# A change to a kernel

A Trainium2 kernel in raw Bass. Each change is traced through the code before it is run; then its result is given, and at the end why.

## The inputs

From the reference program:

~~~python
kernel_name = 'mk_seq_postln_d2_jaxref_r8_9af5e7'
~~~

The reference program's inputs, by name, type and shape:

~~~text
L0_attn_x: float32 [8, 256, 128]
L0_attn_Wq: float32 [128, 128]
L0_attn_Wk: float32 [128, 128]
L0_attn_Wv: float32 [128, 128]
L0_attn_Wo: float32 [128, 128]
L0_ffn_base_W: float32 [128, 128]
L0_ffn_base_b: float32 [128]
L0_ffn_shared_A: float32 [16, 128]
L0_ffn_shared_B: float32 [128, 16]
L0_ffn_routed_A: float32 [6, 16, 128]
L0_ffn_routed_B: float32 [6, 128, 16]
L0_ffn_router_W: float32 [6, 128]
L0_ffn_router_b: float32 [6]
L1_attn_w_qkv: float32 [384, 128]
L1_attn_w_conv1: float32 [128]
L1_ffn_w_gate: float32 [352, 128]
L1_ffn_w_up: float32 [352, 128]
L1_ffn_w_down: float32 [128, 352]
~~~

## The kernel

This version passes the check below. Parts that the changes do not touch are left out, as marked.

~~~python
from contextlib import ExitStack
import concourse.bass as bass
from concourse import mybir
F32 = mybir.dt.float32
I32 = mybir.dt.int32
ALU = mybir.AluOpType
ACT = mybir.ActivationFunctionType
AX_X = mybir.AxisListType.X
P = 128
MM = 512
FP4_BLOCK = 16
FP4_TOP = 6.0
# ... lines 13 to 16 left out
RSQRT_K, RSQRT_M = 0.703952253, 2.38924456
LN_EPS = 1e-5
def seq_layers(nc: bass.Bass, x_in, Wq, Wk, Wv, Wo, base_W, base_b, shared_A, shared_B, routed_A, routed_B,
               router_W, router_b, w_qkv, w_conv1, w_gate, w_up, w_down, out):
    B, S, D = x_in.shape
    TB = S // P
    NT = B * TB
    HEADS = 16
    HD = D // HEADS
    E, R, _ = routed_A.shape
    ER = E * R
    INNER = w_gate.shape[0]
    NB_X = D // FP4_BLOCK
    NB_H = INNER // FP4_BLOCK
    CH = [P, P, INNER - 2 * P]
    HALF_B, HALF_T = B // 2, NT // 2
    HALVES = 2
    QT = MM // D
    NQ = NT // QT
    UNITS = B
    assert D == P and TB == 2 and NT == 16 and E * R == 96 and QT == 4
    with ExitStack() as ctx:
        def sb(name, shape, dt=F32):
            return ctx.enter_context(nc.sbuf_tensor(name, shape, dt))
# ... lines 41 to 43 left out
        bank = [psum[:, i, :] for i in range(8)]
        ident = sb("ident", [P, P])
        cent = sb("cent", [P, P])
        head_mask = sb("head_mask", [P, D])
        batch_rows = sb("batch_rows", [HALF_B, HALF_B, P])
# ... lines 49 to 54 left out
        wqkv = sb("wqkv", [P, 3, D]); wconv = sb("wconv", [P, 1])
# ... lines 56 to 59 left out
        wagent = sb("wagent", [P, 1]); wk2T = sb("wk2T", [P, D]); wv2C = sb("wv2C", [P, D])
# ... lines 61 to 66 left out
        junk = sb("junk", [P, 2 * QT, D])
        ss = sb("ss", [P, 4, NT]); var = sb("var", [P, 4, NT])
        rs = sb("rs", [P, 4, NT]); rs_a = sb("rs_a", [P, NT]); rs_b = sb("rs_b", [P, NT])
        lg = sb("lg", [P, NT, E]); lmax = sb("lmax", [P, NT]); le = sb("le", [P, NT, E]); ld_ = sb("ldiff", [P, NT, E])
# ... lines 71 to 86 stand in the diff
        x_R = x2T[:, :, :].rearrange("p t d -> p (t d)"); x_t = sb("x_t", [P, GX]); x_q = sb("x_q", [P, NT * D])
        xqT = sb("xqT", [P, NT, P])
        HN = TB * INNER
        NBU = TB * NB_H
        sil = sb("sil", [P, 2, HN]); h = sb("h", [P, 2, HN])
        h_am = sb("h_am", [P, 2, NBU]); h_s = sb("h_s", [P, 2, NBU]); h_r = sb("h_r", [P, 2, NBU])
# ... lines 93 to 99 stand in the diff
                 "y1_ps ss1 x1 x1T_ps x1T_sb hr_ps lg lge hw hwT_ps hwT_sb y2_ps ss2 x2 x2T_ps x2T_sb "
                 "agent_ps agent agx_ps agx krow_ps krow_m krow_e kprob kT_ps kT vq_ps vq sc_ps sc srow_ps srow_m srow_e sprob "
                 "sT_ps sT ux_ps ux vrow_ps vrow vb_ps y3 ss3 x3 "
                 "x_n x_R x_c x_q xqT_ps xqT_sb gu_ps sil h h_n h_R h_c h_q hqT_ps hqT_sb y4_ps y4_sb ss4 x4 stored").split()
# ... lines 104 to 108 left out
        def _(sp):
            for k in range(HALVES):
                b0 = k * HALF_B
                sp.dma_start(x0[:, k * HALF_T:(k + 1) * HALF_T, :].rearrange("p (b j) d -> p b j d", j=TB),
                             tok(x_in)[:, b0:b0 + HALF_B]).then_inc(s[f"ld_x{k}"], 16)
                if k == 0:
                    for i, w in enumerate((w_gate, w_up)):
                        sp.dma_start(wgu[:, 3 * i:3 * i + 2, :],
                                     w[0:2 * P, :].rearrange("(c p) d -> p c d", p=P)).then_inc(s["ld_gate"], 16)
                        sp.dma_start(wgu[0:CH[2], 3 * i + 2, :], w[2 * P:INNER, :]).then_inc(s["ld_gate"], 16)
            sp.dma_start(wqkv[:, :, :], w_qkv.rearrange("(c p) d -> p c d", p=P)).then_inc(s["ld_agent"], 16)
            sp.dma_start(wconv[:, :], w_conv1.rearrange("(p a) -> p a", a=1)).then_inc(s["ld_agent"], 16)
            sp.dma_start(wdn[:, :], w_down).then_inc(s["ld_down"], 16)
            for g in range(NQ):
                sp.wait_ge(s["x4"], g + 1)
                sp.dma_start(tok(out)[:, 2 * g:2 * g + 2],
                             x4[:, g * QT:(g + 1) * QT, :].rearrange("p (b j) d -> p b j d", j=TB)).then_inc(s["stored"], 16)
            sp.wait_ge(s["stored"], 16 * NQ)
        @block.gpsimd
        def _(pool):
            pool.memset(ident[:, :], 0.0).then_inc(s["ident_z"], 1)
            pool.wait_ge(s["ident_z"], 1)
            pool.affine_select(out=ident[:, :], in_=ident[:, :], compare_op=ALU.not_equal, fill=1.0, base=0,
                               pattern=[[-1, P]], channel_multiplier=1).then_inc(s["ident"], 1)
            pool.wait_ge(s["ident"], 1)
            pool.tensor_scalar(cent[:, :], ident[:, :], 1.0, -1.0 / D, ALU.mult, ALU.add).then_inc(s["cent"], 1)
            pool.wait_ge(s["cent"], 1)
            pool.memset(wgu[CH[2]:P, 2:6:3, :], 0.0).then_inc(s["pads"], 1)
            pool.wait_ge(s["pads"], 1)
            pool.memset(head_mask[:, :], 1.0).then_inc(s["mask"], 1)
            pool.wait_ge(s["mask"], 1)
            pool.affine_select(out=head_mask[:, :], in_=head_mask[:, :], compare_op=ALU.is_ge, fill=0.0, base=0,
                               pattern=[[-HD, HEADS], [0, HD]], channel_multiplier=1).then_inc(s["mask"], 1)
            pool.wait_ge(s["mask"], 2)
            pool.affine_select(out=head_mask[:, :], in_=head_mask[:, :], compare_op=ALU.is_ge, fill=0.0, base=HD - 1,
                               pattern=[[HD, HEADS], [0, HD]], channel_multiplier=-1).then_inc(s["mask"], 1)
            pool.dma_start(rbias[:, :], router_b.rearrange("(a e) -> a e", a=1).to_broadcast([P, E])).then_inc(s["ld_rb"], 16)
            pool.wait_ge(s["mask"], 3)
            pool.memset(batch_rows[:, :, :], 0.0).then_inc(s["batch_rows"], 1)
            pool.wait_ge(s["batch_rows"], 1)
            pool.affine_select(out=batch_rows[:, :, :], in_=batch_rows[:, :, :], compare_op=ALU.not_equal, fill=1.0,
                               base=0, pattern=[[-1, HALF_B], [0, P]], channel_multiplier=1).then_inc(s["batch_rows"], 1)
            pool.wait_ge(s["batch_rows"], 2)
            pool.memset(hwT[ER:ER + 1, :, :], 1.0).then_inc(s["ones"], 1)
            def blocks(ap):
                return ap.rearrange("p (b k) -> p b k", k=FP4_BLOCK)
            def fp4_value(q, scale, dst, done):
                pool.tensor_tensor(blocks(dst), blocks(q), scale.unsqueeze(2).to_broadcast([P, scale.shape[1], FP4_BLOCK]),
                                   ALU.mult).then_inc(s[done], 1)
            pool.wait_ge(s["ones"], 1)
            pool.wait_ge(s["wgu_c"], 1)
            fp4_value(w_n[:, 0:6 * D], w_s[:, 0:nbw], w_q[:, 0:6 * D], "wgu_q")
# ... lines 161 to 176 stand in the diff
                return b[:, n * w:(n + 1) * w]
            def transposes(b, src, q):
                for i in range(QT):
                    m = pe.transpose(cols(b, i), src[:, q * QT + i, :], ident[:, :])
                return m
            def attn_weights():
                pe.wait_ge(s["ident"], 1)
                pe.wait_ge(s["ld_attn"], 64)
                pe.transpose(cols(bank[7], 0), wq[:, :], ident[:, :])
                pe.transpose(cols(bank[7], 1), wk[:, :], ident[:, :])
                pe.wait_ge(s["cent"], 1)
                pe.matmul(cols(bank[7], 2), wo[:, :], cent[:, :], start=True, stop=True).then_inc(s["w1_ps"], 1)
# ... lines 189 to 195 left out
            def x0_transposes(q):
                if q == 0:
                    pe.wait_ge(s["ident"], 1)
# ... lines 199 to 207 left out
            def scores(k):
                pe.wait_ge(s["gq_sb"], k + 1)
                b0 = k * HALF_B
# ... lines 211 to 242 left out
            def x1_transposes(k):
                for q in (2 * k, 2 * k + 1):
# ... lines 245 to 247 left out
                    else:
                        pe.wait_ge(s["x1T_sb"], q - 1)
                    transposes(bank[q % 2], x1, q).then_inc(s["x1T_ps"], 1)
            def experts_in(k):
                for q in (2 * k, 2 * k + 1):
                    pe.wait_ge(s["x1T_sb"], q + 1)
                    for i in range(QT):
# ... lines 255 to 263 stand in the diff
                        m = pe.transpose(bank[q % 2][0:ER, i * P:(i + 1) * P], hw[:, q * QT + i, :], ident[:, :])
                    m.then_inc(s["hwT_ps"], 1)
            def ffn_out(k):
                pe.wait_ge(s["ones"], 1)
                pe.wait_ge(s["hw"], 2 * k + 2)
                for q in (2 * k, 2 * k + 1):
                    for i in range(QT):
                        t = q * QT + i
                        y = cols(bank[2 + 4 * k + q % 2], i)
                        pe.matmul(y, x1T[:, t, :], weff[:, :], start=True, stop=False)
                        if i == 0:
                            pe.wait_ge(s["hwT_sb"], q + 1)
                        m = pe.matmul(y, hwT[:, t, :], wrbC[:, :], start=False, stop=True)
                    m.then_inc(s["y2_ps"], 1)
            def agent_weights():
                pe.wait_ge(s["ld_agent"], 32)
# ... lines 280 to 282 left out
                pe.matmul(bank[5][:, 2 * D:3 * D], wqkv[:, 2, :], cent[:, :], start=True, stop=True).then_inc(s["w3_ps"], 1)
# ... lines 284 to 290 left out
            def down_weights():
                pe.wait_ge(s["wd_q"], 1)
                pe.wait_ge(s["wgu_sb"], 2)
                for c in range(3):
                    m = pe.matmul(bank[5][0:CH[c], c * D:(c + 1) * D], w_q[:, 6 * D + c * P:6 * D + c * P + CH[c]], cent[:, :],
                                  start=True, stop=True)
                m.then_inc(s["wd_ps"], 1)
# ... lines 298 to 374 stand in the diff
                if u:
                    pe.wait_ge(s["h"], u)
                else:
                    pe.wait_ge(s["x2T_sb"], 4)
                for j in range(TB):
                    for i in range(2):
                        m = pe.matmul(bank[2 * j + i][:, 0:INNER], xqT[:, u * TB + j, :], wguT[:, i, :], start=True, stop=True)
                m.then_inc(s["gu_ps"], 1)
            def down(u):
# ... lines 384 to 398 stand in the diff
                    pe.wait_ge(s["hqT_sb"], TB * u + j + 1)
                    for c in range(3):
                        m = pe.matmul(y, hqT[0:CH[c], u % 2, j, c, :], wdC[0:CH[c], c, :], start=False, stop=(c == 2))
                m.then_inc(s["y4_ps"], 1)
# ... lines 403 to 421 left out
            x1_transposes(0)
            experts_in(0)
            x1_transposes(1)
# ... lines 425 to 468 stand in the diff
                act.dma_start(d[:, :], w).then_inc(s["ld_attn"], 16)
            act.dma_start(wbase[:, :], base_W).then_inc(s["ld_ffn"], 16)
            act.dma_start(wsa[:, :], shared_A).then_inc(s["ld_ffn"], 16)
            act.dma_start(wsb[:, :], shared_B).then_inc(s["ld_ffn"], 16)
            act.dma_start(wra[0:ER, :], routed_A.rearrange("e r i -> (e r) i")).then_inc(s["ld_ffn"], 16)
            act.dma_start(wra[ER:ER + E, :], router_W).then_inc(s["ld_ffn"], 16)
            act.dma_start(wrb[:, 0:ER].rearrange("o (e r) -> o e r", e=E), routed_B.rearrange("e o r -> o e r")).then_inc(s["ld_ffn"], 16)
            act.dma_start(wrb[:, ER:ER + 1], base_b.rearrange("(o a) -> o a", a=1)).then_inc(s["ld_ffn"], 16)
            def copy(o, i, done):
                act.activation(o, i, ACT.Copy).then_inc(s[done], 1)
            def flat(t, lo, n):
                return t[:, lo:lo + n, :].rearrange("p t d -> p (t d)")
# ... lines 481 to 489 left out
            def heads_exp(k):
                act.wait_ge(s["zd"], k + 1)
                b0 = k * HALF_B
                act.activation(zc[:, b0:b0 + HALF_B, :], zc[:, b0:b0 + HALF_B, :], ACT.Exp,
                               scale=float(HD) ** -0.5).then_inc(s["ze"], 1)
# ... lines 495 to 497 left out
            def squares(layer, q, y_of, ready, done, before=None):
                act.wait_ge(s[ready], q + 1)
                if q >= 2:
                    act.wait_ge(s[done], q - 1)
                elif before:
                    act.wait_ge(s[before], NQ - 1 + q)
                for i in range(QT):
                    t = q * QT + i
                    m = act.activation(junk[:, q % 2 * QT + i, :], y_of(t), ACT.Square, accum_out=ss[:, layer, t:t + 1])
                m.then_inc(s[done], 1)
            def y_tile(t):
                q = t // QT
                return bank[2 + 4 * (q // 2) + q % 2][:, (t % QT) * D:(t % QT + 1) * D]
            def groups(k):
                return (2 * k, 2 * k + 1)
# ... lines 513 to 515 left out
            def router_exp(k):
                act.wait_ge(s["lg"], k + 1)
                t0 = k * HALF_T
                act.activation(le[:, t0:t0 + HALF_T, :], ld_[:, t0:t0 + HALF_T, :], ACT.Exp).then_inc(s["lge"], 1)
            def hwT_copy(q):
                act.wait_ge(s["hwT_ps"], q + 1)
                copy(hwT[0:ER, q * QT:(q + 1) * QT, :].rearrange("p t d -> p (t d)"), bank[q % 2][0:ER, :], "hwT_sb")
            def x2T_copy(q):
                act.wait_ge(s["x2T_ps"], q + 1)
                copy(flat(x2T, q * QT, QT), bank[q % 2], "x2T_sb")
# ... lines 526 to 565 stand in the diff
                    act.wait_ge(s["h"], u - 1)
                act.activation(sil[:, u % 2, :].rearrange("p (j n) -> p j n", j=TB), psum[:, 0:2 * TB:2, 0:INNER],
                               ACT.Silu).then_inc(s["sil"], 1)
            def h_abs(u):
                act.wait_ge(s["h_n"], u + 1)
                act.activation(h_R[:, u % 2, :], h_n[:, u % 2, :], ACT.Abs, scale=MAGIC).then_inc(s["h_R"], 1)
# ... lines 572 to 578 left out
            def result(u):
                act.wait_ge(s["y4_ps"], u + 1)
                copy(flat(y4, u * TB, TB), bank[7][:, 0:TB * D], "y4_sb")
                if u >= QT:
                    act.wait_ge(s["ss4"], u - QT + 1)
                elif u == 0:
                    act.wait_ge(s["ss3"], NQ)
# ... lines 586 to 588 left out
                m.then_inc(s["ss4"], 1)
# ... lines 590 to 602 left out
            act.activation(w_R[:, 0:6 * D], w_n[:, 0:6 * D], ACT.Abs, scale=MAGIC).then_inc(s["wgu_R"], 1)
# ... lines 604 to 620 left out
            act.activation(w_R[:, 6 * D:], w_n[:, 6 * D:], ACT.Abs, scale=MAGIC).then_inc(s["wd_R"], 1)
# ... lines 622 to 624 left out
            for q in range(NQ):
                x1T_copy(q)
            router_exp(0)
            hwT_copy(0)
            hwT_copy(1)
# ... lines 630 to 688 stand in the diff
            def link(ins):
                steps[0] += 1
                ins.then_inc(s["dve_step"], 1)
                dve.wait_ge(s["dve_step"], steps[0])
# ... lines 693 to 700 left out
            def fp4_norm(src, inv, dst, done):
                dve.scalar_tensor_tensor(out=blocks(dst), in0=blocks(src), scalar=TIE_DOWN, in1=each(inv),
                                         op0=ALU.mult, op1=ALU.mult).then_inc(s[done], 1)
            def fp4_sum(a, n, t):
                link(dve.scalar_tensor_tensor(out=t, in0=a, scalar=MAGIC_FLOOR, in1=n, op0=ALU.max, op1=ALU.add))
            def fp4_code(a, t, q, done):
# ... lines 707 to 720 stand in the diff
                return b[:, :].rearrange("p (t d) -> p t d", d=D)
            def normalise(layer, q, src, dst, done):
                dve.tensor_tensor(dst[:, q * QT:(q + 1) * QT, :], src, over_features(rs[:, layer, q * QT:(q + 1) * QT]),
                                  ALU.mult).then_inc(s[done], 1)
# ... lines 725 to 728 left out
            def gate_up_first():
                dve.wait_ge(s["ld_gate"], 64)
                dve.wait_ge(s["pads"], 1)
# ... lines 732 to 738 left out
            def down_first():
                dve.wait_ge(s["ld_down"], 16)
                fp4_scale(wdn[:, :], w_am[:, nbw:], w_s[:, nbw:], w_r[:, nbw:])
                fp4_norm(wdn[:, :], w_r[:, nbw:], w_n[:, WN:], "wd_n")
            def down_second():
                dve.wait_ge(s["wd_R"], 1)
                fp4_sum(w_R[:, WN:], w_n[:, WN:], w_t[:, WN:])
                fp4_code(w_R[:, WN:], w_t[:, WN:], w_n[:, WN:], "wd_c")
            def heads(k):
                b0 = k * HALF_B
# ... lines 749 to 760 left out
            def heads_end(k):
                b0 = k * HALF_B
# ... lines 763 to 771 left out
            def attn_map(k):
                b0 = k * HALF_B
# ... lines 774 to 777 left out
            def norm(layer, k, src, dst, squares, done):
                dve.wait_ge(s[squares], 2 * k + 2)
                rsqrt(layer, k * HALF_T, HALF_T)
                for q in (2 * k, 2 * k + 1):
                    normalise(layer, q, src(q), dst, done)
            def router(k):
                t0 = k * HALF_T
# ... lines 785 to 811 left out
                for q in (2 * k, 2 * k + 1):
                    for i in range(QT):
                        t = q * QT + i
                        m = dve.tensor_tensor(hw[:, t, :].rearrange("p (e r) -> p e r", r=R),
# ... lines 816 to 843 stand in the diff
                return t[:, g * GX:(g + 1) * GX]
            def input_first(g):
                src = x3[:, g * QT:(g + 1) * QT, :].rearrange("p t d -> p (t d)")
                n = QT * NB_X
                dve.wait_ge(s["x3"], g + 1)
                fp4_scale(src, x_am[:, g * n:(g + 1) * n], x_s[:, g * n:(g + 1) * n], x_r[:, g * n:(g + 1) * n])
                fp4_norm(src, x_r[:, g * n:(g + 1) * n], xf(x_n, g), "x_n")
# ... lines 851 to 860 stand in the diff
                dve.tensor_tensor(h[:, i, :].rearrange("p (j n) -> p j n", j=TB), sil[:, i, :].rearrange("p (j n) -> p j n", j=TB),
                                  psum[:, 1:2 * TB:2, 0:INNER], ALU.mult).then_inc(s["h"], 1)
                dve.wait_ge(s["h"], u + 1)
                if u >= 2:
                    dve.wait_ge(s["h_q"], u - 1)
                fp4_scale(h[:, i, :], h_am[:, i, :], h_s[:, i, :], h_r[:, i, :])
                fp4_norm(h[:, i, :], h_r[:, i, :], h_n[:, i, :], "h_n")
# ... lines 868 to 880 stand in the diff
            heads(1)
            heads_end(0)
            heads_end(1)
            gate_up_code()
            attn_map(0)
            attn_map(1)
# ... lines 887 to 928 stand in the diff
def kernel(**inputs):
    import numpy as _np
    import concourse.bacc as _bacc
# ... lines 932 to 944 left out
~~~

## The check

Each version is built for the chip and then run in the instruction-level simulator with its race detector on. The run must end, and the outputs must be finite and agree with the reference within bounds. A version can fail by a data race, a semaphore race, a deadlock, NaN or inf, wrong values, a read of memory that it has not written, or a refusal by the build. The simulator fills memory that was never written with NaN and refuses most reads of bytes that still belong to an earlier tile.

## Change 1, to the kernel above

~~~diff
--- before.py
+++ after.py
@@ -71,16 +71,16 @@
         beat = sb("beat", [P, NT, E, E - 1]); rank = sb("rank", [P, NT, E]); top = sb("top", [P, NT, E])
         lsum = sb("lsum", [P, NT]); tsum = sb("tsum", [P, NT]); den = sb("den", [P, NT]); rden = sb("rden", [P, NT])
         gatew = sb("gatew", [P, NT, E]); hw = sb("hw", [P, NT, ER]); hwT = sb("hwT", [ER + 1, NT, P])
-        agent = sb("agent", [P, NT]); agx = sb("agx", [P, HALVES, HALF_B]); krow = sb("krow", [HALF_B, D]); kmax = sb("kmax", [HALF_B, 1])
-        ksum = sb("ksum", [HALF_B, 1]); krec = sb("krec", [HALF_B, 1]); kprob = sb("kprob", [HALF_B, D]); kT = sb("kT", [P, HALF_B])
-        vq = sb("vq", [P, HALF_B]); sc = sb("sc", [P, HALF_T]); srow = sb("srow", [HALF_B, TB * P]); smax = sb("smax", [HALF_B, 1])
-        ssum = sb("ssum", [HALF_B, 1]); srec = sb("srec", [HALF_B, 1]); sprob = sb("sprob", [HALF_B, TB, P]); sT = sb("sT", [P, TB, HALF_B])
-        ux = sb("ux", [P, HALF_B]); vrow = sb("vrow", [HALF_B, D])
+        agent = sb("agent", [P, NT]); agx = sb("agx", [P, HALVES, HALF_B]); krow = sb("krow", [HALF_B, HALVES, D]); kmax = sb("kmax", [HALF_B, HALVES])
+        ksum = sb("ksum", [HALF_B, HALVES]); krec = sb("krec", [HALF_B, HALVES]); kprob = sb("kprob", [HALF_B, HALVES, D]); kT = sb("kT", [P, HALVES, HALF_B])
+        vq = sb("vq", [P, HALVES, HALF_B]); sc = sb("sc", [P, HALVES, HALF_T]); srow = sb("srow", [HALF_B, HALVES, TB * P]); smax = sb("smax", [HALF_B, HALVES])
+        ssum = sb("ssum", [HALF_B, HALVES]); srec = sb("srec", [HALF_B, HALVES]); sprob = sb("sprob", [HALF_B, HALVES, TB, P]); sT = sb("sT", [P, HALVES, TB, HALF_B])
+        ux = sb("ux", [P, HALVES, HALF_B]); vrow = sb("vrow", [HALF_B, HALVES, D])
         y3 = x1
         nbw, nbd = 6 * NB_X, NB_H
         w_am = sb("w_am", [P, nbw + nbd]); w_s = sb("w_s", [P, nbw + nbd]); w_r = sb("w_r", [P, nbw + nbd])
         w_n = sb("w_n", [P, 6 * D + INNER]); w_R = sb("w_R", [P, 6 * D + INNER]); w_t = sb("w_t", [P, 6 * D + INNER])
-        w_q = sb("w_q", [P, 6 * D + INNER])
+        w_q = w_t
         GX = QT * D
         x_am = sb("x_am", [P, NT * NB_X]); x_s = sb("x_s", [P, NT * NB_X]); x_r = sb("x_r", [P, NT * NB_X])
         x_n = x0T[:, :, :].rearrange("p t d -> p (t d)")
@@ -93,7 +93,9 @@
         h_n = sb("h_n", [P, 2, HN]); h_R = sb("h_R", [P, 2, HN]); h_t = sb("h_t", [P, HN]); h_q = sb("h_q", [P, 2, HN])
         hqT = sb("hqT", [P, 2, TB, 3, P])
         y4, x4 = x1T, x0
-        names = ("ld_x0 ld_x1 ld_attn ld_gate ld_down ld_ffn ld_rb ld_agent ident_z ident cent mask batch_rows pads ones "
+        chain_bank = (bank[4], bank[7])
+        LN_STEP = {(2, 0): 1, (2, 1): 1, (2, 2): 2, (2, 3): 2, (3, 0): 3, (3, 1): 3, (3, 2): 4, (3, 3): 5}
+        names = ("rs ld_x0 ld_x1 ld_attn ld_gate ld_down ld_ffn ld_rb ld_agent ident_z ident cent mask batch_rows pads ones "
                  "dve_step act_step "
                  "w1_ps w1_sb w2_ps w2a_sb w2b_ps w2_sb w3_ps w3_sb wgu_n wgu_R wgu_c wgu_q wgu_ps wgu_sb wd_n wd_R wd_c wd_q wd_ps wd_sb "
                  "gram_ps gram_sb x0T_ps x0T_sb gq_ps gq_sb z_ps z_read zd ze attn avT_ps avT_sb mix_ps mix "
@@ -161,16 +163,27 @@
             pool.wait_ge(s["wd_c"], 1)
             pool.wait_ge(s["wgu_q"], 1)
             fp4_value(w_n[:, 6 * D:], w_s[:, nbw:], w_q[:, 6 * D:], "wd_q")
-            for u in range(UNITS):
+            before = [("wd_q", 1)]
+            def input_value(g):
+                n = QT * NB_X
+                pool.wait_ge(s["x_c"], g + 1)
+                pool.wait_ge(s[before[0][0]], before[0][1])
+                fp4_value(x_n[:, g * GX:(g + 1) * GX], x_s[:, g * n:(g + 1) * n], x_q[:, g * GX:(g + 1) * GX], "x_q")
+                before[0] = ("x_q", g + 1)
+            def hidden_value(u):
                 i = u % 2
                 pool.wait_ge(s["h_c"], u + 1)
-                if u == 0:
-                    pool.wait_ge(s["wd_q"], 1)
-                else:
-                    pool.wait_ge(s["h_q"], u)
+                pool.wait_ge(s[before[0][0]], before[0][1])
                 if u >= 2:
                     pool.wait_ge(s["hqT_ps"], TB * (u - 1))
                 fp4_value(h_n[:, i, :], h_s[:, i, :], h_q[:, i, :], "h_q")
+                before[0] = ("h_q", u + 1)
+            input_value(0)
+            input_value(1)
+            for k in range(1, UNITS + 1):
+                hidden_value(k - 1)
+                if k in (1, 3):
+                    input_value(k // 2 + 2)
         @block.tensor
         def _(pe):
             def cols(b, n, w=D):
@@ -255,9 +268,10 @@
                         m = pe.matmul(cols(bank[2 + 4 * k + q % 2], i, ER + E), x1T[:, q * QT + i, :], wraT[:, :], start=True, stop=True)
                     m.then_inc(s["hr_ps"], 1)
             def hw_transposes(k):
-                pe.wait_ge(s["x1T_sb"], 4)
-                if k == 1:
-                    pe.wait_ge(s["x2T_sb"], 2)
+                if k == 0:
+                    pe.wait_ge(s["x1T_sb"], 4)
+                else:
+                    pe.wait_ge(s["hwT_sb"], 2)
                 for q in (2 * k, 2 * k + 1):
                     pe.wait_ge(s["hw"], q + 1)
                     for i in range(QT):
@@ -298,77 +312,72 @@
             def x2_transposes(k):
                 for q in (2 * k, 2 * k + 1):
                     pe.wait_ge(s["x2"], q + 1)
-                    pe.wait_ge(s["hwT_sb"], 2 * k + 2)
+                    pe.wait_ge(s["hwT_sb"] if k == 0 else s["x2T_sb"], 4 if k == 0 else q - 1)
                     transposes(bank[q % 2], x2, q).then_inc(s["x2T_ps"], 1)
             def of(k):
                 return range(k * HALF_T, (k + 1) * HALF_T)
-            A = bank[4]
             def agents(k):
                 pe.wait_ge(s["x2T_sb"], 2 * k + 2)
-                if k:
-                    pe.wait_ge(s["y3"], 2)
-                else:
+                if k == 0:
                     pe.wait_ge(s["wgu_sb"], 2)
                 for t in of(k):
-                    m = pe.matmul(A[:, t % HALF_T:t % HALF_T + 1], x2T[:, t, :], wagent[:, :], start=True, stop=True)
+                    m = pe.matmul(chain_bank[k][:, t % HALF_T:t % HALF_T + 1], x2T[:, t, :], wagent[:, :], start=True, stop=True)
                 m.then_inc(s["agent_ps"], 1)
             def agent_sums(k):
                 pe.wait_ge(s["agent"], k + 1)
                 for t in of(k):
                     b = t // TB % HALF_B
-                    m = pe.matmul(A[:, b:b + 1], x2[:, t, :], agent[:, t:t + 1], start=(t % TB == 0), stop=(t % TB == TB - 1))
+                    m = pe.matmul(chain_bank[k][:, b:b + 1], x2[:, t, :], agent[:, t:t + 1], start=(t % TB == 0), stop=(t % TB == TB - 1))
                 m.then_inc(s["agx_ps"], 1)
             def key_row(k):
                 pe.wait_ge(s["agx"], k + 1)
-                pe.matmul(A[0:HALF_B, 0:D], agx[:, k, :], wk2T[:, :], start=True, stop=True).then_inc(s["krow_ps"], 1)
+                pe.matmul(chain_bank[k][0:HALF_B, 0:D], agx[:, k, :], wk2T[:, :], start=True, stop=True).then_inc(s["krow_ps"], 1)
             def key_column(k):
                 pe.wait_ge(s["kprob"], k + 1)
-                pe.transpose(A[:, 0:HALF_B], kprob[:, :], ident[0:HALF_B, 0:HALF_B]).then_inc(s["kT_ps"], 1)
+                pe.transpose(chain_bank[k][:, 0:HALF_B], kprob[:, k, :], ident[0:HALF_B, 0:HALF_B]).then_inc(s["kT_ps"], 1)
             def value_query(k):
                 pe.wait_ge(s["kT"], k + 1)
-                pe.matmul(A[:, 0:HALF_B], wqkv[:, 2, :], kT[:, :], start=True, stop=True).then_inc(s["vq_ps"], 1)
+                pe.matmul(chain_bank[k][:, 0:HALF_B], wqkv[:, 2, :], kT[:, k, :], start=True, stop=True).then_inc(s["vq_ps"], 1)
             def token_scores(k):
                 pe.wait_ge(s["vq"], k + 1)
                 for t in of(k):
                     b = t // TB % HALF_B
-                    m = pe.matmul(A[:, t % HALF_T:t % HALF_T + 1], x2T[:, t, :], vq[:, b:b + 1], start=True, stop=True)
+                    m = pe.matmul(chain_bank[k][:, t % HALF_T:t % HALF_T + 1], x2T[:, t, :], vq[:, k, b:b + 1], start=True, stop=True)
                 m.then_inc(s["sc_ps"], 1)
             def score_rows(k):
                 pe.wait_ge(s["sc"], k + 1)
                 for j in range(TB):
-                    m = pe.transpose(A[0:HALF_B, j * P:(j + 1) * P], sc[:, j:HALF_T:TB], ident[:, :])
+                    m = pe.transpose(chain_bank[k][0:HALF_B, j * P:(j + 1) * P], sc[:, k, j:HALF_T:TB], ident[:, :])
                 m.then_inc(s["srow_ps"], 1)
             def score_columns(k):
                 pe.wait_ge(s["sprob"], k + 1)
                 for j in range(TB):
-                    m = pe.transpose(A[:, j * HALF_B:(j + 1) * HALF_B], sprob[:, j, :], ident[0:HALF_B, 0:HALF_B])
+                    m = pe.transpose(chain_bank[k][:, j * HALF_B:(j + 1) * HALF_B], sprob[:, k, j, :], ident[0:HALF_B, 0:HALF_B])
                 m.then_inc(s["sT_ps"], 1)
             def token_sums(k):
                 pe.wait_ge(s["sT"], k + 1)
                 for t in of(k):
                     b = t // TB % HALF_B
-                    m = pe.matmul(A[:, b:b + 1], x2[:, t, :], sT[:, t % TB, b:b + 1], start=(t % TB == 0), stop=(t % TB == TB - 1))
+                    m = pe.matmul(chain_bank[k][:, b:b + 1], x2[:, t, :], sT[:, k, t % TB, b:b + 1], start=(t % TB == 0), stop=(t % TB == TB - 1))
                 m.then_inc(s["ux_ps"], 1)
             def value_rows(k):
                 pe.wait_ge(s["ux"], k + 1)
-                pe.matmul(A[0:HALF_B, 0:D], ux[:, :], wv2C[:, :], start=True, stop=True).then_inc(s["vrow_ps"], 1)
+                pe.matmul(chain_bank[k][0:HALF_B, 0:D], ux[:, k, :], wv2C[:, :], start=True, stop=True).then_inc(s["vrow_ps"], 1)
             def spread_rows(k):
                 pe.wait_ge(s["vrow"], k + 1)
                 pe.wait_ge(s["batch_rows"], 2)
                 for b in range(HALF_B):
-                    m = pe.matmul(cols(A, b), batch_rows[:, b, :], vrow[:, :], start=True, stop=True)
+                    m = pe.matmul(cols(chain_bank[k], b), batch_rows[:, b, :], vrow[:, k, :], start=True, stop=True)
                 m.then_inc(s["vb_ps"], 1)
             def input_transposes(g):
                 pe.wait_ge(s["x_q"], g + 1)
                 if g == 0:
-                    pe.wait_ge(s["wd_sb"], 1)
-                elif g >= 2:
-                    pe.wait_ge(s["hqT_sb"], TB * max(0, 2 * g - 3))
-                if g == 1:
-                    pe.wait_ge(s["xqT_sb"], 1)
+                    pe.wait_ge(s["y3"], 2)
+                else:
+                    pe.wait_ge(s["xqT_sb"], g)
                 for i in range(QT):
                     t = g * QT + i
-                    m = pe.transpose(cols(bank[5], i), x_q[:, t * D:(t + 1) * D], ident[:, :])
+                    m = pe.transpose(cols(bank[4], i), x_q[:, t * D:(t + 1) * D], ident[:, :])
                 m.then_inc(s["xqT_ps"], 1)
             def gate_up(u):
                 pe.wait_ge(s["xqT_sb"], u * TB // QT + 1)
@@ -384,15 +393,17 @@
                 pe.wait_ge(s["h_q"], u + 1)
                 if u:
                     pe.wait_ge(s["hqT_sb"], TB * u)
+                else:
+                    pe.wait_ge(s["wd_sb"], 1)
                 for j in range(TB):
-                    if j == 1:
-                        pe.wait_ge(s["xqT_sb"], min(NQ, (u + 1) // 2 + 2))
                     for c in range(3):
                         o = j * INNER + c * P
                         m = pe.transpose(bank[6 - j][0:CH[c], c * P:(c + 1) * P], h_q[:, u % 2, o:o + CH[c]], ident[:, :])
                     m.then_inc(s["hqT_ps"], 1)
                 if u:
                     pe.wait_ge(s["ss4"], u)
+                else:
+                    pe.wait_ge(s["y3"], 4)
                 for j in range(TB):
                     y = cols(bank[7], j)
                     pe.matmul(y, ident[:, :], x3[:, u * TB + j, :], start=True, stop=False)
@@ -425,44 +436,44 @@
             experts_in(1)
             hw_transposes(0)
             ffn_out(0)
-            down_weights()
+            hw_transposes(1)
+            ffn_out(1)
             x2_transposes(0)
             agents(0)
-            hw_transposes(1)
+            x2_transposes(1)
             agent_sums(0)
-            ffn_out(1)
+            agents(1)
             key_row(0)
+            down_weights()
+            agent_sums(1)
             key_column(0)
             value_query(0)
+            key_row(1)
             token_scores(0)
-            x2_transposes(1)
             score_rows(0)
+            key_column(1)
+            value_query(1)
+            token_scores(1)
             score_columns(0)
+            score_rows(1)
             token_sums(0)
             value_rows(0)
             spread_rows(0)
-            agents(1)
-            agent_sums(1)
-            key_row(1)
-            input_transposes(0)
-            gate_up(0)
-            key_column(1)
-            value_query(1)
-            token_scores(1)
-            score_rows(1)
-            input_transposes(1)
-            gate_up(1)
             score_columns(1)
             token_sums(1)
             value_rows(1)
             spread_rows(1)
+            input_transposes(0)
+            gate_up(0)
+            input_transposes(1)
+            gate_up(1)
             for k in range(1, UNITS + 2):
                 if k + 1 < UNITS:
-                    if (k + 1) % 2 == 0 and k > 1:
-                        input_transposes((k + 1) // 2)
                     gate_up(k + 1)
                 if k >= 2:
                     down(k - 2)
+                if k in (2, 4):
+                    input_transposes(k // 2 + 1)
         @block.scalar
         def _(act):
             for w, d in ((Wq, wq), (Wk, wk), (Wv, wv), (Wo, wo)):
@@ -526,40 +537,48 @@
             def small(k, ready, o, i, done):
                 act.wait_ge(s[ready], k + 1)
                 copy(o, i, done)
-            A = bank[4]
             def agent_copy(k):
-                small(k, "agent_ps", agent[:, k * HALF_T:(k + 1) * HALF_T], A[:, 0:HALF_T], "agent")
+                small(k, "agent_ps", agent[:, k * HALF_T:(k + 1) * HALF_T], chain_bank[k][:, 0:HALF_T], "agent")
             def agx_copy(k):
-                small(k, "agx_ps", agx[:, k, :], A[:, 0:HALF_B], "agx")
+                small(k, "agx_ps", agx[:, k, :], chain_bank[k][:, 0:HALF_B], "agx")
             def key_exp(k):
                 act.wait_ge(s["krow_m"], k + 1)
-                act.activation(krow[:, :], A[0:HALF_B, 0:D], ACT.Exp, bias=kmax[:, :], scale=float(D) ** -0.5,
-                               accum_out=ksum[:, :]).then_inc(s["krow_e"], 1)
+                act.activation(krow[:, k, :], chain_bank[k][0:HALF_B, 0:D], ACT.Exp, bias=kmax[:, k:k + 1], scale=float(D) ** -0.5,
+                               accum_out=ksum[:, k:k + 1]).then_inc(s["krow_e"], 1)
             def kT_copy(k):
-                small(k, "kT_ps", kT[:, :], A[:, 0:HALF_B], "kT")
+                small(k, "kT_ps", kT[:, k, :], chain_bank[k][:, 0:HALF_B], "kT")
             def vq_copy(k):
-                small(k, "vq_ps", vq[:, :], A[:, 0:HALF_B], "vq")
+                small(k, "vq_ps", vq[:, k, :], chain_bank[k][:, 0:HALF_B], "vq")
             def score_copy(k):
-                small(k, "sc_ps", sc[:, :], A[:, 0:HALF_T], "sc")
+                small(k, "sc_ps", sc[:, k, :], chain_bank[k][:, 0:HALF_T], "sc")
             def score_exp(k):
                 act.wait_ge(s["srow_m"], k + 1)
-                act.activation(srow[:, :], A[0:HALF_B, 0:TB * P], ACT.Exp, bias=smax[:, :],
-                               accum_out=ssum[:, :]).then_inc(s["srow_e"], 1)
+                act.activation(srow[:, k, :], chain_bank[k][0:HALF_B, 0:TB * P], ACT.Exp, bias=smax[:, k:k + 1],
+                               accum_out=ssum[:, k:k + 1]).then_inc(s["srow_e"], 1)
             def sT_copy(k):
-                small(k, "sT_ps", sT[:, :, :].rearrange("p j b -> p (j b)"), A[:, 0:TB * HALF_B], "sT")
+                small(k, "sT_ps", sT[:, k, :, :].rearrange("p j b -> p (j b)"), chain_bank[k][:, 0:TB * HALF_B], "sT")
             def ux_copy(k):
-                small(k, "ux_ps", ux[:, :], A[:, 0:HALF_B], "ux")
+                small(k, "ux_ps", ux[:, k, :], chain_bank[k][:, 0:HALF_B], "ux")
             def vrow_copy(k):
-                small(k, "vrow_ps", vrow[:, :], A[0:HALF_B, 0:D], "vrow")
+                small(k, "vrow_ps", vrow[:, k, :], chain_bank[k][0:HALF_B, 0:D], "vrow")
             def y3_squares(k):
                 for q in groups(k):
                     squares(2, q, lambda t: y3[:, t, :], "y3", "ss3", "ss2")
+            def normalise(layer, q):
+                y, x, done = {2: (y3, x3, "x3"), 3: (y4, x4, "x4")}[layer]
+                act.wait_ge(s["rs"], LN_STEP[layer, q])
+                if layer == 3:
+                    act.wait_ge(s["y4_sb"], 2 * (q + 1))
+                for i in range(QT):
+                    t = q * QT + i
+                    m = act.activation(x[:, t, :], y[:, t, :], ACT.Copy, scale=rs[:, layer, t:t + 1])
+                m.then_inc(s[done], 1)
             def input_abs(g):
                 act.wait_ge(s["x_n"], g + 1)
                 act.activation(x_R[:, g * GX:(g + 1) * GX], x_n[:, g * GX:(g + 1) * GX], ACT.Abs, scale=MAGIC).then_inc(s["x_R"], 1)
             def input_T(g):
                 act.wait_ge(s["xqT_ps"], g + 1)
-                copy(flat(xqT, g * QT, QT), bank[5], "xqT_sb")
+                copy(flat(xqT, g * QT, QT), bank[4], "xqT_sb")
             def silu(u):
                 act.wait_ge(s["gu_ps"], u + 1)
                 if u >= 2:
@@ -630,59 +649,68 @@
             router_exp(1)
             for q in groups(0):
                 squares(1, q, y_tile, "y2_ps", "ss2", "ss1")
+            hwT_copy(2)
+            hwT_copy(3)
+            for q in groups(1):
+                squares(1, q, y_tile, "y2_ps", "ss2", "ss1")
+            x2T_copy(0)
+            x2T_copy(1)
+            agent_copy(0)
+            x2T_copy(2)
+            x2T_copy(3)
+            agx_copy(0)
+            agent_copy(1)
+            key_exp(0)
             act.wait_ge(s["wd_ps"], 1)
             act.activation(wdC[:, 0:2, :].rearrange("p c d -> p (c d)"), bank[5][:, 0:2 * D], ACT.Copy)
             copy(wdC[0:CH[2], 2, :], bank[5][0:CH[2], 2 * D:3 * D], "wd_sb")
-            x2T_copy(0)
-            x2T_copy(1)
-            agent_copy(0)
-            hwT_copy(2)
-            hwT_copy(3)
-            agx_copy(0)
-            for q in groups(1):
-                squares(1, q, y_tile, "y2_ps", "ss2", "ss1")
-            key_exp(0)
             kT_copy(0)
+            agx_copy(1)
             vq_copy(0)
+            key_exp(1)
             score_copy(0)
-            x2T_copy(2)
-            x2T_copy(3)
+            kT_copy(1)
             score_exp(0)
+            vq_copy(1)
+            score_copy(1)
             sT_copy(0)
+            score_exp(1)
             ux_copy(0)
             vrow_copy(0)
+            sT_copy(1)
             y3_squares(0)
-            agent_copy(1)
-            agx_copy(1)
+            ux_copy(1)
+            vrow_copy(1)
+            normalise(2, 0)
+            normalise(2, 1)
             input_abs(0)
-            key_exp(1)
+            y3_squares(1)
             input_T(0)
-            kT_copy(1)
-            vq_copy(1)
-            score_copy(1)
-            score_exp(1)
             silu(0)
             input_abs(1)
+            input_T(1)
             h_abs(0)
-            input_T(1)
-            sT_copy(1)
-            ux_copy(1)
             silu(1)
-            vrow_copy(1)
-            y3_squares(1)
+            normalise(2, 2)
+            normalise(2, 3)
             for k in range(1, UNITS + 2):
                 if k + 1 < UNITS:
-                    if (k + 1) % 2 == 0 and k > 1:
-                        input_T((k + 1) // 2)
                     silu(k + 1)
                 if k >= 2:
                     h_T(k - 2)
                 if k < UNITS:
                     h_abs(k)
-                if k in (2, 4):
-                    input_abs(k // 2 + 1)
+                if k in (1, 3):
+                    input_abs(k // 2 + 2)
                 if k >= 2:
                     result(k - 2)
+                if k in (2, 4):
+                    input_T(k // 2 + 1)
+                if k == 6:
+                    normalise(3, 0)
+                    normalise(3, 1)
+            normalise(3, 2)
+            normalise(3, 3)
         @block.vector
         def _(dve):
             steps = [0]
@@ -707,14 +735,18 @@
                 dve.scalar_tensor_tensor(out=q, in0=a, scalar=MAGIC_FLOOR, in1=t, op0=ALU.max, op1=ALU.subtract).then_inc(s[done], 1)
             def fp4_value(q, scale, dst, done):
                 dve.tensor_tensor(blocks(dst), blocks(q), each(scale), ALU.mult).then_inc(s[done], 1)
-            def rsqrt(layer, t0, n):
+            def rsqrt(layer, t0, n, done=None):
                 v, y, a, b = var[:, layer, t0:t0 + n], rs[:, layer, t0:t0 + n], rs_a[:, t0:t0 + n], rs_b[:, t0:t0 + n]
                 link(dve.tensor_scalar(v, ss[:, layer, t0:t0 + n], 1.0 / D, LN_EPS, ALU.mult, ALU.add))
                 link(dve.tensor_scalar(y.bitcast(I32), v.bitcast(I32), -0.5, RSQRT_BITS, ALU.mult, ALU.add))
-                for k, m in ((-RSQRT_K, RSQRT_K * RSQRT_M), (-0.5, 1.5)):
+                for last, k, m in ((False, -RSQRT_K, RSQRT_K * RSQRT_M), (True, -0.5, 1.5)):
                     link(dve.scalar_tensor_tensor(out=a, in0=y, scalar=k, in1=y, op0=ALU.mult, op1=ALU.mult))
                     link(dve.tensor_tensor(b, a, v, ALU.mult))
-                    link(dve.scalar_tensor_tensor(out=y, in0=b, scalar=m, in1=y, op0=ALU.add, op1=ALU.mult))
+                    step = dve.scalar_tensor_tensor(out=y, in0=b, scalar=m, in1=y, op0=ALU.add, op1=ALU.mult)
+                    if last and done:
+                        step.then_inc(s[done], 1)
+                    else:
+                        link(step)
             def over_features(ap):
                 return ap.unsqueeze(2).to_broadcast([P, ap.shape[1], D])
             def tiles(b):
@@ -816,28 +848,27 @@
                                               hr(q, 0, ER)[:, i, :].rearrange("p (e r) -> p e r", r=R),
                                               gatew[:, t, :].unsqueeze(2).to_broadcast([P, E, R]), ALU.mult)
                     m.then_inc(s["hw"], 1)
-            A = bank[4]
             def key_max(k):
                 dve.wait_ge(s["krow_ps"], k + 1)
-                link(dve.tensor_reduce(kmax[:, :], A[0:HALF_B, 0:D], AX_X, ALU.max))
-                dve.tensor_scalar(kmax[:, :], kmax[:, :], -float(D) ** -0.5, None, ALU.mult).then_inc(s["krow_m"], 1)
+                link(dve.tensor_reduce(kmax[:, k:k + 1], chain_bank[k][0:HALF_B, 0:D], AX_X, ALU.max))
+                dve.tensor_scalar(kmax[:, k:k + 1], kmax[:, k:k + 1], -float(D) ** -0.5, None, ALU.mult).then_inc(s["krow_m"], 1)
             def key_prob(k):
                 dve.wait_ge(s["krow_e"], k + 1)
-                link(dve.reciprocal(krec[:, :], ksum[:, :]))
-                dve.tensor_scalar(kprob[:, :], krow[:, :], krec[:, :], None, ALU.mult).then_inc(s["kprob"], 1)
+                link(dve.reciprocal(krec[:, k:k + 1], ksum[:, k:k + 1]))
+                dve.tensor_scalar(kprob[:, k, :], krow[:, k, :], krec[:, k:k + 1], None, ALU.mult).then_inc(s["kprob"], 1)
             def score_max(k):
                 dve.wait_ge(s["srow_ps"], k + 1)
-                dve.tensor_reduce(smax[:, :], A[0:HALF_B, 0:TB * P], AX_X, ALU.max, negate=True).then_inc(s["srow_m"], 1)
+                dve.tensor_reduce(smax[:, k:k + 1], chain_bank[k][0:HALF_B, 0:TB * P], AX_X, ALU.max, negate=True).then_inc(s["srow_m"], 1)
             def score_prob(k):
                 dve.wait_ge(s["srow_e"], k + 1)
-                link(dve.reciprocal(srec[:, :], ssum[:, :]))
-                dve.tensor_scalar(sprob[:, :, :].rearrange("b j p -> b (j p)"), srow[:, :], srec[:, :], None, ALU.mult).then_inc(s["sprob"], 1)
+                link(dve.reciprocal(srec[:, k:k + 1], ssum[:, k:k + 1]))
+                dve.tensor_scalar(sprob[:, k, :, :].rearrange("b j p -> b (j p)"), srow[:, k, :], srec[:, k:k + 1], None, ALU.mult).then_inc(s["sprob"], 1)
             def agent_out(k):
                 dve.wait_ge(s["vb_ps"], k + 1)
                 for q in (2 * k, 2 * k + 1):
                     b0 = 2 * (q % 2)
                     dve.tensor_tensor(y3[:, q * QT:(q + 1) * QT, :].rearrange("p (b j) d -> p b j d", j=TB),
-                                      tiles(A)[:, b0:b0 + 2, :].unsqueeze(2).to_broadcast([P, 2, TB, D]),
+                                      tiles(chain_bank[k])[:, b0:b0 + 2, :].unsqueeze(2).to_broadcast([P, 2, TB, D]),
                                       x2[:, q * QT:(q + 1) * QT, :].rearrange("p (b j) d -> p b j d", j=TB),
                                       ALU.add).then_inc(s["y3"], 1)
             def xf(t, g):
@@ -851,10 +882,10 @@
             def input_second(g):
                 n = QT * NB_X
                 dve.wait_ge(s["x_R"], g + 1)
+                if g:
+                    dve.wait_ge(s["x_c"], g)
                 fp4_sum(xf(x_R, g), xf(x_n, g), x_t[:, :])
                 fp4_code(xf(x_R, g), x_t[:, :], xf(x_n, g), "x_c")
-                dve.wait_ge(s["x_c"], g + 1)
-                fp4_value(xf(x_n, g), x_s[:, g * n:(g + 1) * n], xf(x_q, g), "x_q")
             def hidden_first(u):
                 i = u % 2
                 dve.wait_ge(s["sil"], u + 1)
@@ -868,13 +899,13 @@
             def hidden_second(u):
                 i = u % 2
                 dve.wait_ge(s["h_R"], u + 1)
+                if u:
+                    dve.wait_ge(s["h_c"], u)
                 fp4_sum(h_R[:, i, :], h_n[:, i, :], h_t[:, :])
                 fp4_code(h_R[:, i, :], h_t[:, :], h_n[:, i, :], "h_c")
-            def last_norm(q0, n):
-                dve.wait_ge(s["ss4"], 2 * (q0 + n))
-                rsqrt(3, q0 * QT, n * QT)
-                for q in range(q0, q0 + n):
-                    normalise(3, q, y4[:, q * QT:(q + 1) * QT, :], x4, "x4")
+            def spread(layer, squares, q0, n):
+                dve.wait_ge(s[squares], (q0 + n) * (2 if layer == 3 else 1))
+                rsqrt(layer, q0 * QT, n * QT, "rs")
             gate_up_first()
             heads(0)
             gate_up_sum()
@@ -887,42 +918,40 @@
             down_first()
             norm(0, 0, lambda q: tiles(q_bank(q)), x1, "ss1", "x1")
             norm(0, 1, lambda q: tiles(q_bank(q)), x1, "ss1", "x1")
-            down_second()
             router(0)
             router(1)
             norm(1, 0, lambda q: tiles(q_bank(q)), x2, "ss2", "x2")
             norm(1, 1, lambda q: tiles(q_bank(q)), x2, "ss2", "x2")
+            down_second()
             key_max(0)
             key_prob(0)
+            key_max(1)
+            key_prob(1)
             score_max(0)
             score_prob(0)
+            score_max(1)
+            score_prob(1)
             agent_out(0)
-            norm(2, 0, lambda q: y3[:, q * QT:(q + 1) * QT, :], x3, "ss3", "x3")
+            spread(2, "ss3", 0, 2)
+            agent_out(1)
             input_first(0)
-            key_max(1)
             input_second(0)
-            key_prob(1)
+            spread(2, "ss3", 2, 2)
             input_first(1)
-            score_max(1)
+            input_second(1)
             hidden_first(0)
-            input_second(1)
-            score_prob(1)
             for k in range(1, UNITS + 1):
                 if k < UNITS:
                     hidden_first(k)
-                if k == 2:
-                    norm(2, 1, lambda q: y3[:, q * QT:(q + 1) * QT, :], x3, "ss3", "x3")
-                if k in (2, 4):
-                    input_first(k // 2 + 1)
+                if k in (1, 3):
+                    input_first(k // 2 + 2)
                 hidden_second(k - 1)
-                if k in (2, 4):
-                    input_second(k // 2 + 1)
-                if k == 1:
-                    agent_out(1)
-                if k == 7:
-                    last_norm(0, 2)
-            last_norm(2, 1)
-            last_norm(3, 1)
+                if k in (1, 3):
+                    input_second(k // 2 + 2)
+                if k == 6:
+                    spread(3, "ss4", 0, 2)
+            spread(3, "ss4", 2, 1)
+            spread(3, "ss4", 3, 1)
 _INS = ['L0_attn_x', 'L0_attn_Wq', 'L0_attn_Wk', 'L0_attn_Wv', 'L0_attn_Wo', 'L0_ffn_base_W', 'L0_ffn_base_b',
         'L0_ffn_shared_A', 'L0_ffn_shared_B', 'L0_ffn_routed_A', 'L0_ffn_routed_B', 'L0_ffn_router_W',
         'L0_ffn_router_b', 'L1_attn_w_qkv', 'L1_attn_w_conv1', 'L1_ffn_w_gate', 'L1_ffn_w_up', 'L1_ffn_w_down']
~~~

### Trace

1. Inventory, in diff order.
- Buffers: the chain buffers (`krow` to `vrow`) gain a HALVES axis, and `w_q = w_t`.
- Names: `chain_bank = (bank[4], bank[7])`, `LN_STEP`, and a semaphore `rs`.
- Pool: takes over `x_q`, with a `before` chain through `x_q` and `h_q`.
- PE: new waits in `hw_transposes`, `x2_transposes`, `agents`, `input_transposes` (now bank 4) and `down`. The two chains interleave.
- ACT: chain copies use `chain_bank[k]`; `normalise` for layers 2 and 3 moves here; new order.
- DVE: `rsqrt` may end on `rs`; `x_t` and `h_t` gain waits; `spread` replaces the late norms; new order.

2. Does `w_q = w_t` let Pool overwrite values DVE still needs? `fp4_sum` writes `w_t`, and `fp4_code` reads it and increments `wgu_c` or `wd_c`. Pool waits `wgu_c` 1 before writing columns 0:6D, and `wd_c` 1 before 6D onward. `down_weights` reads those after `wd_q` 1. The column ranges are disjoint between the two weights, so the waits close this. The alias also frees more per partition (6D+INNER floats) than the second half of the small chain buffers costs.

3. Banks 0 and 1. `hw_transposes(0)` waits `x1T_sb` 4. `hw_transposes(1)` waits `hwT_sb` 2, meaning both first-half copies have left banks 0 and 1. `x2_transposes(0)` waits `hwT_sb` 4; for q=2 and 3 it waits `x2T_sb` 1 and 2. Each reuse follows the reader of the same bank. `gate_up(0)` then waits `x2T_sb` 4.

4. Bank 7 is the riskiest new use: `ffn_out(1)` put group 3 of y2 there. `agents(1)` waits only `x2T_sb` 4. That copy follows the transposes for q=3, which wait `x2` 4, and `norm(1, 1)` increments `x2` as its read of bank 7 completes. The ACT squares of bank 7 were counted in `ss2` 4, which that norm awaits. Both readers are finished. At the far end, `down(0)` waits `y3` 4, after `agent_out(1)` has read bank 7.

5. Bank 4. `agents(0)` keeps `wgu_sb` 2. `input_transposes(0)` waits `y3` 2, so both increments of `agent_out(0)` are in. Trips g=1..3 wait `xqT_sb` 1, 2, 3. Bank 5 is now used by `down_weights` and then the h transposes for j=1; `down(0)` waits `wd_sb` 1, and later trips wait `hqT_sb` TB*u. No bank is shared by unordered engines.

6. Could the interleaved chains block one another?
- Heads: PE runs agents(0), x2_transposes(1), agent_sums(0), agents(1), key_row(0), down_weights, agent_sums(1). ACT runs agent_copy(0), x2T copies 2 and 3, agx_copy(0), agent_copy(1), key_exp(0), wdC copies. `down_weights` needs `wd_q`; DVE issues `down_second` before `key_max(0)`, so Pool gets `wd_c`.
- Middle: `key_row(1)` needs `agx` 2, which ACT copies before vq_copy(0). `key_exp(1)` needs `krow_m` 2, DVE's item after key_prob(0). `score_exp(0)` needs `score_max(0)`, after key_prob(1), whose `krow_e` 2 ACT has already issued.
- Tail: `score_exp(1)` precedes ux_copy(0) on ACT; it needs score_rows(1), which PE runs before token_sums(0). sT_copy(1) needs score_columns(1), which follows spread_rows(0) needing `vrow` 1, already copied. The order advances.

7. Handover to the feed-forward part. DVE: agent_out(0), spread (`ss3` 2, `rs` becomes 1), agent_out(1), input_first(0) (`x3` 1), input_second(0), spread (`ss3` 4, `rs` 2). ACT: y3_squares(0), ux_copy(1), vrow_copy(1), normalise(2,0) and (2,1), input_abs(0), y3_squares(1), input_T(0). agent_out(1) needs `vb_ps` 2, which needs vrow_copy(1), and that does not await DVE's later items. input_T(0) needs `x_q` 1 from Pool, which needs `x_c` 1 from input_second(0). input_abs(1) needs `x_n` 2, after the second spread, whose squares precede it.

8. Loop by hand.
- k=1: ACT silu(2) needs gate_up(2), with `h` 2 and `xqT_sb` 2; both are in. DVE input_first(2) needs `x3` 3, from normalise(2,2) before the loop; input_second(2) needs input_abs(2).
- k=2: DVE hidden_first(2) needs `h_q` 1; Pool's order is input 0, 1, hidden 0, input 2, hidden 1. PE does gate_up(3), down(0), input_transposes(2); ACT does silu(3), h_T(0), h_abs(2), result(0), input_T(2).
- k=3: gate_up(4) needs `xqT_sb` 3, present. Pool hidden 2 needs `hqT_ps` 2, from down(0).
- k=5: gate_up(6) needs `xqT_sb` 4, from input_transposes(3) at k=4.
- k=6: spread needs `ss4` 4, results 0..3, finished in ACT's k=5. ACT then awaits `rs` 3; its h_abs(6) needs hidden_first(6), issued before that spread.
- k=9 ends with result(7); spreads wait `ss4` 6 and 8. No cycle appears.

9. Does `LN_STEP` match? Spreads occur as (2: 0–1), (2: 2–3), (3: 0–1), (3: 2), (3: 3), giving `rs` 1 to 5, as the table says. DVE alone increments `rs`. `x3` and `x4` are now incremented only by ACT, and `x_q` only by Pool, with its own earlier counts awaited.

10. Does the unlinked last `rsqrt` step expose `rs_b`? Layer 3 rewrites columns 0:8 after ACT consumed `rs` 1 and DVE waited `x3`; columns 8:16 follow `x3` 3 and 4 likewise. `rs` and `var` are per layer. The consumers of the new `rs` values wait on the completing increment.

11. Scratch reuse. `x_t` is rewritten after `x_c` g, `h_t` after `h_c` u. `h_n` and `h_s` are rewritten after `h_q` u-1, Pool's read. `x_R` overlays x2T: input_abs(0) follows score_copy(0), and input_abs(2) follows score_copy(1), so PE's reads are over. `x_q` and `x_n` have a separate slice per g. The residual matmul's x3 is reached through `x_q` and `h_q`.

12. `normalise` on ACT: layer 3 waits `y4_sb` 2(q+1), which is units 2q and 2q+1, four tiles, matching. ACT is a strict FIFO by the Trainium skill's ScalarE queue description, yet the explicit wait covers y4 anyway. `ACT.Copy` with a `[128,1]` scale: the ScalarE page allows a per-partition pointer scale before the function. Pool's multiply touches SBUF only, so the GpSimd bar on PSUM is respected.

13. Weighing. No fault emerges. The riskiest new access is chain 1 in bank 7, closed by `x2T_sb` 4 through `x2` 4 at the start and `y3` 4 at the end. What remains uncertain is the left-out aliasing of x3 and the builder's view of the Copy scale. The forecast is a pass.

Verdict before the run: it passes the check (chance of passing: 80 in 100).

### Result

The version passed the check.

## Why change 1 passed

A near version failed with a data race:

~~~text
RaceCondition: Single-core race (core 0)
WRITE(h_t) without proper synchronization with prior op READ(h_t) which is DVE instruction #248, but this WRITE is only synchronized with DVE instructions through #247.
Prior Instruction I-1599 : DVE TensorScalarPtr wait:S[s_dve_step]>=144 out=[dt.float32@h_n_set:[[1408, 128], [1, 704]]] in=[dt.float32@h_R_set:[[1408, 128], [1, 704]], 5242880, dt.float32@h_t_set:[[704, 128], [1, 704]]] op0=AluOpType.max reverse0=False op1=AluOpType.subtract reverse1=False apply_transpose=False is_tensor_scalar_addr=False is_scalar_tensor_tensor=True is_tensor_tensor_scan=False negate_second_output=False  update:S[s_h_c]++1
[cut]
~~~

From that version to this one:

~~~diff
--- before.py
+++ after.py
@@ -579,5 +579,5 @@
             def input_T(g):
                 act.wait_ge(s["xqT_ps"], g + 1)
-                copy(flat(xqT, g * QT, QT), bank[5], "xqT_sb")
+                copy(flat(xqT, g * QT, QT), bank[4], "xqT_sb")
             def silu(u):
                 act.wait_ge(s["gu_ps"], u + 1)
@@ -883,4 +883,6 @@
                 n = QT * NB_X
                 dve.wait_ge(s["x_R"], g + 1)
+                if g:
+                    dve.wait_ge(s["x_c"], g)
                 fp4_sum(xf(x_R, g), xf(x_n, g), x_t[:, :])
                 fp4_code(xf(x_R, g), x_t[:, :], xf(x_n, g), "x_c")
@@ -898,4 +900,6 @@
                 i = u % 2
                 dve.wait_ge(s["h_R"], u + 1)
+                if u:
+                    dve.wait_ge(s["h_c"], u)
                 fp4_sum(h_R[:, i, :], h_n[:, i, :], h_t[:, :])
                 fp4_code(h_R[:, i, :], h_t[:, :], h_n[:, i, :], "h_c")
~~~

The easiest place to break is the single-buffered scratch `h_t` (and `x_t`), which the Vector instructions of successive units share. In `hidden_second(u)`, `fp4_sum` writes `h_t` and is linked through `dve_step`, but `fp4_code` reads `h_t` and increments only `h_c`. Unit u+1's `fp4_sum` writes `h_t` again. What keeps it right is `dve.wait_ge(s["h_c"], u)` under `if u:`, with `dve.wait_ge(s["x_c"], g)` as its twin for `x_t`.

The near version lacks both lines. Its message names a READ of `h_t` by DVE instruction #248, the `TensorScalarPtr` updating `S[s_h_c]++1`, and a WRITE of `h_t` ordered only through #247. That is `fp4_code` of one unit against the next unit's `fp4_sum`. The rule comes from the message: the checker does not take Vector program order as ordering a read before a later write.

For `h_t`, the change moves the layer 3 norm of groups 0 and 1, with its linked `rsqrt` steps, from `k == 7` to `k == 6`. Without the `h_c` wait, nothing between `hidden_second(6)` and `hidden_second(7)` then waits on `fp4_code` or on later Vector work; earlier units still had the `h` wait in `hidden_first`. For `x_t`, the change removes from `input_second` the `dve.wait_ge(s["x_c"], g + 1)` and the Vector multiply, but linked Vector steps still stand between the trips, and no printed run shows a race on `x_t`.

The near version also copied `xqT` from `bank[5]` while PE transposes into `bank[4]`; no printed run shows that fault's own failure.

On a chip. No chip run of this version is shown, and a pass in the simulator leaves that open.

The trace in hindsight. The forecast was right. Step 11 decided it: "`x_t` is rewritten after `x_c` g, `h_t` after `h_c` u" names the very waits, though briefly and without the Vector read that they order. Step 5 settled the bank 4 transposes; it did not quote the matching `bank[4]` copy in `input_T`.

Step 13 is weak in ranking: it calls bank 7 the riskiest access, whereas the near version raced on `h_t`.

Step 11's "`x_R` overlays x2T" is printed. Step 4 rests partly on left-out lines for the earlier bank 7 users. The pass settles step 13's two doubts, the aliasing of x3 and the builder's view of the Copy scale, for the build and the simulator only. Step 1 slips once: it lists `agents` among the new waits, where the diff only drops the wait on `y3` 2 and keeps `wgu_sb` 2.

To carry over. When Vector work is reordered or moved to another engine, check each single-buffered scratch: the next write needs a wait that covers the last read, such as one on the increment of that read or of a later Vector compute instruction, or an explicit drain, since the checker does not count Vector program order.
